# A change to a kernel

A Trainium2 kernel in Tile. Each change is traced through the code before it is run; then its result is given, and at the end why.

## The inputs

The reference program's inputs, by name, type and shape:

~~~text
x: float32 [625, 1024]
src: int32 [20000]
dst: int32 [20000]
edge_type_2: int32 [20000]
L0_gnn_ln_weight: float32 [1024]
L0_gnn_W_rel: float32 [2, 1024, 286]
L0_gnn_W_root: float32 [1024, 286]
L0_gnn_conv_bias: float32 [286]
L0_gnn_wo_weight: float32 [286, 1024]
L0_ffn_rW: float32 [1024, 8]
L0_ffn_rb: float32 [8]
L0_ffn_W1: float32 [8, 1024, 256]
L0_ffn_b1: float32 [8, 256]
L0_ffn_W2: float32 [8, 256, 1024]
L0_ffn_b2: float32 [8, 1024]
L0_ffn_sW1: float32 [2, 1024, 256]
L0_ffn_sb1: float32 [2, 256]
L0_ffn_sW2: float32 [2, 256, 1024]
L0_ffn_sb2: float32 [2, 1024]
~~~

## The kernel

This version passes the check below. Parts that the changes do not touch are left out, as marked.

~~~python
from contextlib import ExitStack
import concourse.bass as bass
import concourse.tile as tile
from concourse import mybir
from concourse._compat import with_exitstack
from concourse.masks import make_identity
F32 = mybir.dt.float32
F16 = mybir.dt.float16
BF16 = mybir.dt.bfloat16
I32 = mybir.dt.int32
I16 = mybir.dt.int16
AF = mybir.ActivationFunctionType
ALU = mybir.AluOpType
AX = mybir.AxisListType
N = 625
D = 1024
E = 20000
R = 2
F = 286
H = 256
NE = 8
NS = 2
TP = 125
NT = N // TP
KD = D // 128
EP = 125
EC = E // EP
WD = 64
NW = 10
ND = NW * WD
SH = 313
PACK = 4096
ROUND = 1.5 * 2.0**23
SLACK = 384
BAND = [
# ... lines 36 to 38 left out
QC = 32
NJ = 14
NM = 5
FK = 96
NFK = 3
HK = H // 128
LN_EPS = 1e-5
T5_EPS = 1e-6
# ... lines 47 to 70 left out
):
    nc = tc.nc
    const = ctx.enter_context(tc.tile_pool(name="const", bufs=1))
    big = ctx.enter_context(tc.tile_pool(name="big", bufs=1))
    small = ctx.enter_context(tc.tile_pool(name="small", bufs=3))
    rows = ctx.enter_context(tc.tile_pool(name="rows", bufs=3))
    wts = ctx.enter_context(tc.tile_pool(name="wts", bufs=2))
    psum = ctx.enter_context(tc.tile_pool(name="psum", bufs=1, space=bass.MemoryType.PSUM))
    def ps_acc(name):
        return psum.tile([128, 512], F32, tag="acc", name=name, bufs=5)
    def ps_mm(name):
        return psum.tile([128, 512], F32, tag="mm", name=name, bufs=3)
    def bcast_rows(v, parts):
        return bass.AP(tensor=v.tensor, offset=v.offset, ap=[[0, parts], [1, v.shape[0]]])
    src_i = const.tile([EP, EC], I32, name="src_i")
    dst_i = const.tile([EP, EC], I32, name="dst_i")
    ety_i = const.tile([EP, EC], I32, name="ety_i")
# ... lines 88 to 90 left out
    xh = big.tile([TP, NT, D], F32, name="xh")
    for t in range(NT):
        nc.sync.dma_start(xh[:, t, :], x[t * TP : (t + 1) * TP, :])
    NV = KD + (NS + NE) * HK
    vec = const.tile([NV, 128], F32, name="vec")
# ... lines 96 to 98 left out
    cb = const.tile([TP, F], F32, name="cb")
    nc.scalar.dma_start(cb, bcast_rows(conv_bias, TP))
    rb_t = const.tile([TP, NE], F32, name="rb_t")
    nc.scalar.dma_start(rb_t, bcast_rows(rb, TP))
    b2x = const.tile([NS + NE, D], F32, name="b2x")
    nc.scalar.dma_start(b2x[:NS], sb2)
    nc.scalar.dma_start(b2x[NS:], b2)
    rw_t = const.tile([128, KD, NE], F32, name="rw_t")
    nc.scalar.dma_start(rw_t, rW.rearrange("(k p) e -> p k e", p=128))
    gnn = ExitStack()
    gbig = gnn.enter_context(tc.tile_pool(name="gbig", bufs=1))
    oneh = gnn.enter_context(tc.tile_pool(name="oneh", bufs=5))
    grow = gnn.enter_context(tc.tile_pool(name="grow", bufs=2))
    wg = gbig.tile([128, KD, R + 1, F], F32, name="wg")
# ... lines 113 to 115 left out
    wo_t = gbig.tile([FK, NFK, D], F32, name="wo_t")
    FL = F - 2 * FK
# ... lines 118 to 121 left out
    def load_expert(i):
        w1 = wts.tile([128, KD, H], F32, tag="w1", name=f"w1_{i}")
        w2 = wts.tile([128, HK, D], F32, tag="w2", name=f"w2_{i}")
        nc.sync.dma_start(w1, experts[i][0].rearrange("(k p) h -> p k h", p=128))
        nc.sync.dma_start(w2, experts[i][1].rearrange("(k p) d -> p k d", p=128))
        loaded[i] = (w1, w2)
    KEYS = R * N
    iota = const.tile([128, KEYS], F16, name="iota")
    nc.gpsimd.iota(iota, pattern=[[1, KEYS]], base=0, channel_multiplier=0,
                   allow_small_or_imprecise_dtypes=True)
    ident = const.tile([128, 128], F32, name="ident")
    make_identity(nc, ident)
    lower = const.tile([TP, NE, NE], F32, name="lower")
# ... lines 135 to 137 left out
    srcf = const.tile([EP, EC], F32, name="srcf")
    nc.vector.tensor_copy(srcf, src_i)
    key = const.tile([EP, EC], F32, name="key")
    nc.vector.scalar_tensor_tensor(key, ety_i, float(N), dst_i, op0=ALU.mult, op1=ALU.add)
    def rsqrt(v, scale, eps, name):
        c = small.tile([TP, 4], F32, tag="rsq", name=name)
        nc.vector.tensor_scalar(c[:, 0:1], v, scale, eps, op0=ALU.mult, op1=ALU.add)
        nc.scalar.activation(c[:, 1:2], c[:, 0:1], AF.Sqrt)
        nc.vector.reciprocal(c[:, 2:3], c[:, 1:2])
        nc.vector.scalar_tensor_tensor(c[:, 3:4], c[:, 2:3], c[:, 0:1], c[:, 2:3],
                                       op0=ALU.mult, op1=ALU.mult)
        nc.vector.tensor_scalar(c[:, 3:4], c[:, 3:4], -0.5, 1.5, op0=ALU.mult, op1=ALU.add)
        r = small.tile([TP, 1], F32, tag="rsqo", name=name + "o")
        nc.vector.tensor_mul(r, c[:, 2:3], c[:, 3:4])
        return r
    def layernorm(row, h, name):
        st = small.tile([TP, 2, 6], F32, tag="st", name=name + "s")
        for s in range(2):
            nc.vector.bn_stats(st[:, s, :], row[:, s * 512 : (s + 1) * 512])
        mv = small.tile([TP, 2], F32, tag="mv", name=name + "m")
        nc.vector.bn_aggr(mv, st.rearrange("p a b -> p (a b)"))
        rstd = rsqrt(mv[:, 1:2], 1.0, LN_EPS, name + "r")
        nc.vector.tensor_scalar(h, row, mv[:, 0:1], rstd, op0=ALU.subtract, op1=ALU.mult)
    vT = const.tile([128, NV], F32, name="vT")
    def transpose_vec():
        p = ps_mm("p_vec")
        nc.tensor.transpose(p[:, :NV], vec, ident[:NV, :NV])
        nc.vector.tensor_copy(vT, p[:, :NV])
    hns = {}
    def norms(t):
        h = rows.tile([TP, D], F32, tag="h", name=f"h_{t}")
        layernorm(xh[:, t, :], h, f"ln1_{t}")
        hn = grow.tile([TP, D], F32, tag="hn", name=f"hn_{t}", bufs=1)
        ss = small.tile([TP, 1], F32, tag="ss", name=f"ss_{t}")
        nc.scalar.activation(hn, h, AF.Square, accum_out=ss)
        r2 = rsqrt(ss, 1.0 / D, T5_EPS, f"t5_{t}")
        nc.scalar.activation(hn, h, AF.Copy, scale=r2)
        nc.vector.tensor_add(xh[:, t, :], xh[:, t, :], h)
        hns[t] = hn
    nT = big.tile([128, KD, N], F32, tag="actT", name="nT")
    def to_columns(t, row, colT, scaled):
        for g in range(2):
            p = ps_mm(f"p_t{g}_{t}")
            pv = p[:, : 4 * TP].rearrange("p (k n) -> p k n", k=4)
            for k in range(4):
                at = (4 * g + k) * 128
                nc.tensor.transpose(pv[:, k, :], row[:, at : at + 128], ident[:TP, :TP])
            o = colT[:, 4 * g : 4 * g + 4, t * TP : (t + 1) * TP]
            if scaled:
                w = vT[:, 4 * g : 4 * g + 4][:, :, None].to_broadcast([128, 4, TP])
                nc.vector.tensor_mul(o, pv, w)
            else:
                nc.scalar.copy(o, pv)
    CT = gbig.tile([128, NM, KEYS], F32, name="CT")
    PASSES = [(0, 418), (418, 418), (836, KEYS - 836)]
    def count_pass(i, between):
        c0, cn = PASSES[i]
        accs = [ps_acc(f"cnt_{i}_{m}") for m in range(NM)]
        for c in range(EC):
            oh_s = oneh.tile([EP, NM * 128], F16, tag="oh_s", name=f"ohs_{i}_{c}")
            nc.vector.tensor_scalar(oh_s, iota[:EP, : NM * 128], srcf[:, c : c + 1], None,
                                    op0=ALU.is_equal)
            oh_k = oneh.tile([EP, 418], F16, tag="oh_k", name=f"ohk_{i}_{c}")
# ... lines 201 to 211 left out
    P = gbig.tile([128, NM, R, F + 1], F32, name="P")
    nc.gpsimd.memset(P[:, :, :, F : F + 1], 1.0)
    agg = gbig.tile([TP, NT, F], F32, name="agg")
    rows_of = [min(128, N - 128 * m) for m in range(NM)]
    def project():
        for m in range(NM):
            n = rows_of[m]
            for r in range(R):
                p = ps_mm(f"p_rel_{m}_{r}")
                for k in range(KD):
                    nc.tensor.matmul(p[:n, :F], nT[:, k, m * 128 : m * 128 + n], wg[:, k, r, :],
                                     start=(k == 0), stop=(k == KD - 1))
                nc.scalar.copy(P[:n, m, r, :F], p[:n, :F])
        for d in range(NT):
            p = ps_mm(f"p_root_{d}")
            for k in range(KD):
                nc.tensor.matmul(p[:TP, :F], nT[:, k, d * TP : (d + 1) * TP], wg[:, k, R, :],
                                 start=(k == 0), stop=(k == KD - 1))
            nc.vector.tensor_add(agg[:, d, :], p[:TP, :F], cb)
    def aggregate(d, r):
        p = ps_mm(f"p_agg_{d}_{r}")
        at = r * N + d * TP
        for m in range(NM):
            n = rows_of[m]
            nc.tensor.matmul(p[:TP, : F + 1], CT[:n, m, at : at + TP], P[:n, m, r, :],
                             start=(m == 0), stop=(m == NM - 1))
        inv = small.tile([TP, 2], F32, tag="inv", name=f"inv_{d}_{r}")
        nc.vector.tensor_scalar(inv[:, 0:1], p[:TP, F : F + 1], 1.0, None, op0=ALU.max)
        nc.vector.reciprocal(inv[:, 1:2], inv[:, 0:1])
        nc.vector.scalar_tensor_tensor(agg[:, d, :], p[:TP, :F], inv[:, 1:2], agg[:, d, :],
                                       op0=ALU.mult, op1=ALU.add)
    els = {}
    def elu(d):
        z = agg[:, d, :]
        lo = grow.tile([TP, F], F32, tag="lo", name=f"lo_{d}")
        nc.vector.tensor_scalar(lo, z, 0.0, None, op0=ALU.min)
        nc.scalar.activation(lo, lo, AF.Exp)
        el = grow.tile([TP, NFK * FK], F32, tag="el", name=f"el_{d}", bufs=3)
        nc.vector.memset(el[:, F:], 0.0)
        nc.vector.tensor_scalar(el[:, :F], z, 0.0, None, op0=ALU.max)
        nc.vector.scalar_tensor_tensor(el[:, :F], lo, -1.0, el[:, :F], op0=ALU.add, op1=ALU.add)
        els[d] = el
    h2s = {}
    def output_proj(d):
        p = ps_mm(f"p_elT_{d}")
        pv = p[:FK, : NFK * TP].rearrange("p (k n) -> p k n", k=NFK)
        for k in range(NFK):
            nc.tensor.transpose(pv[:, k, :], els[d][:, k * FK : (k + 1) * FK], ident[:TP, :TP])
        eT = grow.tile([FK, NFK, TP], F32, tag="eT", name=f"eT_{d}")
# ... lines 261 to 269 left out
        h2 = rows.tile([TP, D], F32, tag="h", name=f"h2_{d}")
        layernorm(xh[:, d, :], h2, f"ln2_{d}")
        h2s[d] = h2
    def between0(c):
        t, at = divmod(c, EC // NT)
        if at == 8:
            norms(t)
        if at == 24:
            if t == 0:
                transpose_vec()
            to_columns(t, hns[t], nT, True)
# ... lines 281 to 286 left out
    h2T = big.tile([128, KD, N], F32, tag="actT", name="h2T")
    gates = const.tile([TP, NT, NE], F32, name="gates")
    def gate(d):
        p = ps_mm(f"p_gate_{d}")
        for k in range(KD):
            nc.tensor.matmul(p[:TP, :NE], h2T[:, k, d * TP : (d + 1) * TP], rw_t[:, k, :],
                             start=(k == 0), stop=(k == KD - 1))
        nc.vector.tensor_add(gates[:, d, :], p[:TP, :NE], rb_t)
# ... lines 295 to 303 left out
    hid = ctx.enter_context(tc.tile_pool(name="hid", bufs=2))
    for d in range(NT):
        gate(d)
    w = const.tile([TP, NT, NS + NE], F32, name="w")
    wT = const.tile([NS + NE, N], F32, name="wT")
    def route():
# ... lines 310 to 312 left out
        above = const.tile(full, F32, name="above")
        equal = const.tile(full, F32, name="equal")
# ... lines 315 to 318 left out
        sel = const.tile([TP, NT, NE], F32, name="sel")
        nc.vector.tensor_reduce(sel, above, axis=AX.X, op=ALU.add)
        nc.vector.tensor_scalar(sel, sel, 1.5, None, op0=ALU.is_lt)
        top = const.tile([TP, NT], F32, name="top")
        nc.vector.tensor_reduce(top, gates, axis=AX.X, op=ALU.max)
        ex = const.tile([TP, NT, NE], F32, name="ex")
# ... lines 325 to 328 left out
        tot = const.tile([TP, NT], F32, name="tot")
        nc.vector.tensor_reduce(tot, ex, axis=AX.X, op=ALU.add)
        inv = const.tile([TP, NT], F32, name="tot_inv")
# ... lines 332 to 349 left out
    CUTS = ((0, 313), (313, N))
    def expert_in(i):
        w1, _ = loaded[i]
        hT = hid.tile([128, HK, N], F32, tag="hT", name=f"hT_{i}")
        for t in range(HK):
            b = KD + i * HK + t
            for a, z in CUTS:
                p = ps_mm(f"p_h_{i}_{t}_{a}")
                for k in range(KD):
                    nc.tensor.matmul(p[:, : z - a], w1[:, k, t * 128 : (t + 1) * 128],
                                     h2T[:, k, a:z], start=(k == 0), stop=(k == KD - 1))
                nc.scalar.activation(hT[:, t, a:z], p[:, : z - a], AF.Gelu, bias=vT[:, b : b + 1])
        hTs[i] = hT
# ... lines 363 to 410 left out
):
    nc = tc.nc
    def pool(stack, name, bufs=1, side="left", **kw):
        return stack.enter_context(tc.tile_pool(name=name, bufs=bufs, side=side,
                                                reuse_waits="tile", **kw))
    const = pool(ctx, "const")
    small = pool(ctx, "small", 3)
    psum = ctx.enter_context(tc.tile_pool(name="psum", bufs=1, space=bass.MemoryType.PSUM))
    dram = ctx.enter_context(tc.tile_pool(name="dram", bufs=1, space=bass.MemoryType.DRAM))
    h2d = dram.tile([N, D], F32, name="h2d")
    x1d = dram.tile([N, D], F32, name="x1d")
    ysd = dram.tile([NJ * 128, D], F32, name="ysd")
    def ps_acc(name):
        return psum.tile([128, 512], F32, tag="acc", name=name, bufs=5)
    def ps_mm(name):
        return psum.tile([128, 512], F32, tag="mm", name=name, bufs=3)
    def bcast_rows(v, parts):
        return bass.AP(tensor=v.tensor, offset=v.offset, ap=[[0, parts], [1, v.shape[0]]])
    gnn = ExitStack()
    gbig = pool(gnn, "gbig")
    gsum = pool(gnn, "gsum")
    rows = pool(gnn, "rows", NT)
    grow = pool(gnn, "grow", 2)
# ... lines 434 to 439 left out
    PARTS = (slice(0, 112), slice(112, TP))
    EH = EC // 2
    rows_i = {}
    for name, v, eng in (("dst", dst, nc.sync), ("ety", edge_type, nc.scalar), ("src", src, nc.scalar)):
        ti = fbig.tile([EH, 2 * EP], I32, name=f"{name}_i")
        eng.dma_start(ti, v.rearrange("(c p) -> c p", p=2 * EP))
        rows_i[name] = ti
    xh = gsum.tile([TP, NT, D], F32, name="xh")
    xr = x.rearrange("(t p) d -> p t d", p=TP)
    for ts in (slice(0, 2), slice(2, NT)):
        for r in PARTS:
            nc.sync.dma_start(xh[r, ts, :], xr[r, ts, :])
    wg = fbig.tile([128, KD, R + 1, F], F32, name="wg")
    for r in range(R):
        nc.sync.dma_start(wg[:, :, r, :], W_rel[r].rearrange("(k p) f -> p k f", p=128))
    nc.sync.dma_start(wg[:, :, R, :], W_root.rearrange("(k p) f -> p k f", p=128))
    ident = const.tile([128, 128], F32, name="ident")
    make_identity(nc, ident)
    KEYS = R * ND
    iota = fbig.tile([128, 128], F16, name="iota")
    nc.gpsimd.iota(iota, pattern=[[1, 128]], base=0, channel_multiplier=0,
                   allow_small_or_imprecise_dtypes=True)
    iotk = fbig.tile([128, KEYS], F16, name="iotk")
    nc.gpsimd.iota(iotk, pattern=[[WD, NW], [ND, R], [1, WD]], base=0, channel_multiplier=0,
                   allow_small_or_imprecise_dtypes=True)
    onec = const.tile([128, 1], F32, name="onec")
    nc.vector.memset(onec, 1.0)
    epsc = {}
    for i, eps in enumerate((LN_EPS, T5_EPS)):
        epsc[eps] = const.tile([TP, 1], F32, name=f"eps_{i}")
        nc.vector.memset(epsc[eps], eps)
    NV = KD + (NS + NE) * HK
    vec = fbig.tile([NV, 128], F32, name="vec")
    nc.gpsimd.dma_start(vec[:KD], ln_w.rearrange("(k p) -> k p", p=128))
    nc.gpsimd.dma_start(vec[KD : KD + NS * HK], sb1.rearrange("e (t p) -> (e t) p", p=128))
    nc.gpsimd.dma_start(vec[KD + NS * HK : NV], b1.rearrange("e (t p) -> (e t) p", p=128))
    cb = gbig.tile([TP, F], F32, name="cb")
    nc.gpsimd.dma_start(cb, bcast_rows(conv_bias, TP))
    rb_t = const.tile([128, 1], F32, name="rb_t")
    nc.vector.memset(rb_t, 0.0)
    for i in range(NT - 1):
        nc.gpsimd.dma_start(rb_t[QC * i : QC * i + NE], rb.rearrange("(e o) -> e o", o=1))
    b2x = gbig.tile([3 * QC, D], F32, name="b2x")
    nc.gpsimd.memset(b2x, 0.0)
    for i in range(9):
        at = i // 3 * QC + i % 3 * (NS + NE)
        nc.gpsimd.dma_start(b2x[at : at + NS], sb2)
        nc.gpsimd.dma_start(b2x[at + NS : at + NS + NE], b2)
    b23 = const.tile([3 * QC, D], BF16, name="b23")
    b2h = gbig.tile([3 * QC, D], BF16, name="b2h")
    def bias_parts():
        for j in range(3):
            nc.gpsimd.tensor_copy(b2h, b2x)
            nc.gpsimd.tensor_copy(b23[j * QC : (j + 1) * QC], b2h[j * QC : (j + 1) * QC])
            if j < 2:
                nc.gpsimd.tensor_sub(b2x, b2x, b2h)
    rw_t = const.tile([128, KD, QC], F32, name="rw_t")
    nc.vector.memset(rw_t[:, :, NE:], 0.0)
    nc.gpsimd.dma_start(rw_t[:, :, :NE], rW.rearrange("(k p) e -> p k e", p=128))
    wo_t = gbig.tile([FK, NFK, D], F32, name="wo_t")
    FL = F - 2 * FK
    nc.sync.dma_start(wo_t[:, :2, :], wo[: 2 * FK].rearrange("(t p) m -> p t m", p=FK))
    nc.sync.dma_start(wo_t[:FL, 2, :], wo[2 * FK :])
    SP_, KW_, VV_ = range(3)
    cols = fbig.tile([EP, 3, EC, 2], F16, name="cols")
    def edge_columns():
        rowf = fbig.tile([EH, 2, 2 * EP], F32, name="rowf")
        nc.vector.tensor_copy(rowf[:, 0], rows_i["src"])
        nc.vector.scalar_tensor_tensor(rowf[:, 1], rows_i["ety"], float(ND), rows_i["dst"],
                                       op0=ALU.mult, op1=ALU.add)
        p = ps_mm("p_edge")
        pv = p[:EP, : 2 * EC].rearrange("p (a j c) -> p a j c", a=2, j=2)
        for a in (0, 1):
            for j in range(2):
                nc.tensor.transpose(pv[:, a, j, :], rowf[:, a, j * EP : (j + 1) * EP], ident[:EH, :EH])
        wide = [EP, EH, 2, 2]
        def column(v):
            return v.rearrange("p (c j) b -> p c j b", j=2)
        def pairs(v):
            return v.rearrange("p j c -> p c j")[:, :, :, None].to_broadcast(wide)
        q = fbig.tile([EP, 3, 2, EH], F32, name="q")
        nc.vector.tensor_scalar(q[:, 0], pv[:, 0], -float(TP // 2), 1.0 / TP, op0=ALU.add, op1=ALU.mult)
        nc.vector.tensor_scalar(q[:, 1], q[:, 0], ROUND, -ROUND, op0=ALU.add, op1=ALU.add)
        nc.vector.scalar_tensor_tensor(q[:, 2], q[:, 1], -float(TP), pv[:, 0], op0=ALU.mult, op1=ALU.add)
        nc.vector.tensor_copy(column(cols[:, SP_]), pairs(q[:, 2]))
        nc.vector.tensor_scalar(column(cols[:, VV_].bitcast(I16)), pairs(q[:, 1]), 4096.0, 7168.0,
                                op0=ALU.mult, op1=ALU.add)
        nc.vector.tensor_copy(column(cols[:, KW_]), pairs(pv[:, 1]))
    flagf = const.tile([1, 2], F32, name="flagf")
    deg = const.tile([TP, R * NT], F32, name="deg")
    def check():
        p = ps_mm("p_deg")
        nc.tensor.matmul(p[:1, : R * NT], onec[:TP], deg, start=True, stop=True)
        nc.vector.tensor_reduce(flagf[:, 0:1], p[:1, : R * NT], axis=AX.X, op=ALU.add)
        nc.vector.tensor_scalar(flagf[:, 0:1], flagf[:, 0:1], float(E), None, op0=ALU.not_equal)
    def rsqrt(v, eps, name):
        c = small.tile([TP, 4], F32, tag="rsq", name=name)
        nc.scalar.activation(c[:, 3:4], v, AF.Sqrt, bias=epsc[eps])
        nc.vector.reciprocal(c[:, 0:1], c[:, 3:4])
        nc.vector.scalar_tensor_tensor(c[:, 1:2], v, eps, c[:, 0:1], op0=ALU.add, op1=ALU.mult)
        nc.vector.scalar_tensor_tensor(c[:, 2:3], c[:, 1:2], -0.5, c[:, 0:1],
                                       op0=ALU.mult, op1=ALU.mult)
        r = small.tile([TP, 1], F32, tag="rsqo", name=name + "o")
        nc.vector.scalar_tensor_tensor(r, c[:, 2:3], 1.5, c[:, 0:1], op0=ALU.add, op1=ALU.mult)
        return r
    def layernorm(row, h, name):
        st = small.tile([TP, 2, 6], F32, tag="st", name=name + "s")
        for s in range(2):
            nc.vector.bn_stats(st[:, s, :], row[:, s * 512 : (s + 1) * 512])
        mv = small.tile([TP, 2], F32, tag="mv", name=name + "m")
        nc.vector.bn_aggr(mv, st.rearrange("p a b -> p (a b)"))
        rstd = rsqrt(mv[:, 1:2], LN_EPS, name + "r")
        nc.vector.tensor_scalar(h, row, mv[:, 0:1], rstd, op0=ALU.subtract, op1=ALU.mult)
        return mv[:, 1:2], rstd
    vT = const.tile([128, NV], F32, name="vT")
    def transpose_vec():
        p = ps_mm("p_vec")
        nc.tensor.transpose(p[:, :NV], vec, ident[:NV, :NV])
        nc.vector.tensor_copy(vT, p[:, :NV])
    hs = {}
    r2 = const.tile([TP, 2, NT], F32, name="r2")
    def norms(t):
        h = rows.tile([TP, D], F32, tag="h", name=f"h_{t}")
        var, rstd = layernorm(xh[:, t, :], h, f"ln1_{t}")
        ms = small.tile([TP, 1], F32, tag="ms", name=f"ms_{t}")
        nc.vector.scalar_tensor_tensor(ms, var, rstd, rstd, op0=ALU.mult, op1=ALU.mult)
        r = rsqrt(ms, T5_EPS, f"t5_{t}")
        nc.vector.tensor_copy(r2[:, 0, t : t + 1], r)
        nc.vector.tensor_scalar(r2[:, 1, t : t + 1], r, 16.0 ** -t, None, op0=ALU.mult)
        hs[t] = h
    def add_h(t):
        nc.vector.tensor_add(xh[:, t, :], xh[:, t, :], hs[t])
    nT = fbig.tile([128, KD, N], F32, name="nT")
    def to_columns(t, row, colT, scaled):
        for g in range(2):
            p = ps_mm(f"p_t{g}_{t}")
            pv = p[:, : 4 * TP].rearrange("p (k n) -> p k n", k=4)
            for k in range(4):
                at = (4 * g + k) * 128
                nc.tensor.transpose(pv[:, k, :], row[:, at : at + 128], ident[:TP, :TP])
            o = colT[:, 4 * g : 4 * g + 4, t * TP : (t + 1) * TP]
            if scaled:
                for k in range(4):
                    at = 4 * g + k
                    nc.scalar.activation(o[:, k, :], pv[:, k, :], AF.Copy, scale=vT[:, at : at + 1])
            else:
                nc.scalar.copy(o, pv)
    CT = cbig.tile([TP, NT, KEYS], F32, name="CT")
    mask = const.tile([TP, NT], I32, name="mask")
    for m in range(NT):
        nc.gpsimd.memset(mask[:, m : m + 1], 15 << 4 * m)
    def count_out(w, acc):
        xi = crow.tile([TP, R * WD], I32, tag="xi", name=f"xi_{w}")
        nc.scalar.activation(xi, acc[:TP, : R * WD], AF.Copy, scale=256.0)
        five = [TP, NT, R * WD]
        ct = crow.tile(five, I32, tag="ct", name=f"ct_{w}")
        nc.vector.tensor_tensor(ct, xi[:, None, :].to_broadcast(five),
                                mask[:, :, None].to_broadcast(five), op=ALU.bitwise_and)
        for r in range(R):
            o = CT[:, :, r * ND + w * WD : r * ND + (w + 1) * WD]
            nc.scalar.copy(o, ct[:, :, r * WD : (r + 1) * WD])
    GROUP = 4
    groups = []
    for c in range(EC):
        if groups and len(groups[-1]) < GROUP and BAND[groups[-1][0]] == BAND[c]:
            groups[-1].append(c)
        else:
            groups.append([c])
    def count_windows(between):
        accs = {}
        for cs in groups:
            c0, g = cs[0], len(cs)
            lo, hi = BAND[c0]
            kn = (hi - lo + 1) * 128
            oh_s = oneh.tile([EP, GROUP, 128], F16, tag="oh_s", name=f"ohs_{c0}")
            oh_k = oneh.tile([EP, GROUP, 256], F16, tag="oh_k", name=f"ohk_{c0}")
            def both(what, n):
                return [EP, g, n // 2, 2], cols[:, what, c0 : c0 + g][:, :, None, :].to_broadcast([EP, g, n // 2, 2])
            def halves(v):
                return v.rearrange("p g (a b) -> p g a b", b=2)
            shape, key = both(SP_, 128)
            row = iota[:EP].rearrange("p (a b) -> p a b", b=2)
            os = halves(oh_s[:, :g, :])
            nc.vector.tensor_tensor(os, row[:, None].to_broadcast(shape), key, op=ALU.is_equal)
            nc.vector.tensor_tensor(os, os, both(VV_, 128)[1], op=ALU.mult)
            shape, key = both(KW_, kn)
            row = iotk[:EP, lo * 128 : lo * 128 + kn].rearrange("p (a b) -> p a b", b=2)
            nc.vector.tensor_tensor(halves(oh_k[:, :g, :kn]), row[:, None].to_broadcast(shape), key,
                                    op=ALU.is_equal)
            for i, c in enumerate(cs):
                for w in range(lo, hi + 1):
                    first = c == 0 or BAND[c - 1][1] < w
                    last = c == EC - 1 or BAND[c + 1][0] > w
                    if first:
                        accs[w] = ps_acc(f"cnt_{w}")
                    nc.tensor.matmul(accs[w][:, : R * WD], oh_s[:, i, :],
                                     oh_k[:, i, (w - lo) * 128 : (w - lo + 1) * 128],
                                     start=first, stop=last)
                    if last:
                        count_out(w, accs.pop(w))
                between(c)
    P = cbig.tile([TP, NT, R, F + 1], F32, name="P")
    for m in range(NT):
        nc.gpsimd.memset(P[:, m, :, F : F + 1], 16.0 ** -m)
    agg = gbig.tile([TP, NT, F], F32, name="agg")
    def project(i):
        m, r = divmod(i, R + 1)
        p = ps_acc(f"p_pr_{m}_{r}")
        for k in range(KD):
            nc.tensor.matmul(p[:TP, :F], nT[:, k, m * TP : (m + 1) * TP], wg[:, k, r, :],
                             start=(k == 0), stop=(k == KD - 1))
        if r < R:
            nc.scalar.activation(P[:, m, r, :F], p[:TP, :F], AF.Copy, scale=r2[:, 1, m : m + 1])
        else:
            nc.vector.scalar_tensor_tensor(agg[:, m, :], p[:TP, :F], r2[:, 0, m : m + 1], cb,
                                           op0=ALU.mult, op1=ALU.add)
    def aggregate(d, r):
        p = ps_mm(f"p_agg_{d}_{r}")
        at = r * ND + d * TP
        for m in range(NT):
            nc.tensor.matmul(p[:TP, : F + 1], CT[:, m, at : at + TP], P[:, m, r, :],
                             start=(m == 0), stop=(m == NT - 1))
        nc.scalar.copy(deg[:, R * d + r : R * d + r + 1], p[:TP, F : F + 1])
        inv = small.tile([TP, 2], F32, tag="inv", name=f"inv_{d}_{r}")
        nc.vector.tensor_scalar(inv[:, 0:1], p[:TP, F : F + 1], 1.0, None, op0=ALU.max)
        nc.vector.reciprocal(inv[:, 1:2], inv[:, 0:1])
        nc.vector.scalar_tensor_tensor(agg[:, d, :], p[:TP, :F], inv[:, 1:2], agg[:, d, :],
                                       op0=ALU.mult, op1=ALU.add)
    els = {}
    def elu(d):
        z = agg[:, d, :]
        lo = grow.tile([TP, F], F32, tag="lo", name=f"lo_{d}")
        nc.vector.tensor_scalar(lo, z, 0.0, None, op0=ALU.min)
        nc.scalar.activation(lo, lo, AF.Exp)
        el = grow.tile([TP, NFK * FK], F32, tag="el", name=f"el_{d}", bufs=2)
        nc.vector.memset(el[:, F:], 0.0)
        nc.vector.tensor_scalar(el[:, :F], z, 0.0, None, op0=ALU.max)
        nc.vector.scalar_tensor_tensor(el[:, :F], lo, -1.0, el[:, :F], op0=ALU.add, op1=ALU.add)
        els[d] = el
    eTs = {}
    def elu_columns(d):
        p = ps_mm(f"p_elT_{d}")
        pv = p[:FK, : NFK * TP].rearrange("p (k n) -> p k n", k=NFK)
        for k in range(NFK):
            nc.tensor.transpose(pv[:, k, :], els[d][:, k * FK : (k + 1) * FK], ident[:TP, :TP])
        eT = grow.tile([FK, NFK, TP], F32, tag="eT", name=f"eT_{d}", bufs=NT)
        nc.scalar.copy(eT, pv)
        eTs[d] = eT
    h2s = {}
    def output_proj(d):
        eT = eTs[d]
        for s in range(2):
            at = slice(s * 512, (s + 1) * 512)
            p = ps_acc(f"p_y_{d}_{s}")
            for k in range(NFK):
# ... lines 695 to 697 left out
            nc.vector.tensor_add(xh[:, d, at], xh[:, d, at], p[:TP, :])
        h2 = rows.tile([TP, D], F32, tag="h", name=f"h2_{d}")
        layernorm(xh[:, d, :], h2, f"ln2_{d}")
        h2s[d] = h2
        for g in PARTS:
            at = slice(d * TP + g.start, d * TP + g.stop)
            nc.gpsimd.dma_start(h2d[at, :], h2[g, :])
            nc.gpsimd.dma_start(x1d[at, :], xh[g, d, :])
    edge_columns()
    def between(c):
        t, at = divmod(c, 6)
        if t < NT and at == 0:
            norms(t)
        if t < NT and at == 4:
            if t == 0:
                transpose_vec()
            to_columns(t, hs[t], nT, True)
        t, at = divmod(c - 24, 6)
        if t >= 0 and at == 0 and t < NT * (R + 1):
            project(t)
        t, at = divmod(c - 60, 16)
        if t >= 0 and at == 0 and t < NT:
            add_h(t)
        t, at = divmod(c - 112, 12)
        if t >= 0 and at == 0 and t < NT - 1:
            for r in range(R):
                aggregate(t, r)
            elu(t)
        if t >= 1 and at == 0 and t - 1 < NT - 1:
            elu_columns(t - 1)
# ... lines 728 to 731 left out
    w1a = pool(in_w, "w1a", side="right").tile([128, NE, KD, H], F32, name="w1a")
    def load_w1(es):
        for e in es:
            nc.sync.dma_start(w1a[:, e], W1[e].rearrange("(k p) h -> p k h", p=128))
    load_w1(range(2))
    sh_in = ExitStack()
    for s in range(NT + 2):
        if s == 0:
            for r in range(R):
                aggregate(NT - 1, r)
            elu_columns(NT - 2)
            elu(NT - 1)
            check()
            cnts.close()
            shi = pool(sh_in, "shi", side="right")
            sw1 = shi.tile([128, NS, KD, H], F32, name="sw1")
            for i in range(NS):
                nc.sync.dma_start(sw1[:, i], sW1[i].rearrange("(k p) h -> p k h", p=128))
            load_w1(range(2, NE))
            h2T = shi.tile([128, KD, N], F32, name="h2T")
        if s < NT:
            output_proj(s)
        if s == 0:
            elu_columns(NT - 1)
        if 0 <= s - 2 < NT:
            to_columns(s - 2, h2s[s - 2], h2T, False)
    gnn.close()
    hid = pool(ctx, "hid")
    io = pool(ctx, "io", 3)
    w2a = pool(ctx, "w2a").tile([128, NE, HK, D], F32, name="w2a")
    for e in range(NE):
        nc.sync.dma_start(w2a[:, e], W2[e].rearrange("(k p) d -> p k d", p=128))
    CUTS = ((0, 313), (313, N))
    gT = hid.tile([128, 2, TP], F32, name="gT")
    gates = const.tile([TP, NT, NE], F32, name="gates")
    def gate():
        p = ps_mm("p_gate")
        for ts in (range(NT - 1), range(NT - 1, NT)):
            at = ts[0] // (NT - 1)
            for k in range(KD):
# ... lines 772 to 779 left out
        pv = p[:TP, : NT * QC].rearrange("p (t e) -> p t e", t=NT)
        nc.vector.tensor_copy(gates, pv[:, :, :NE])
    w = const.tile([TP, NT, NS + NE], F32, name="w")
    wT = hid.tile([3 * QC, N], BF16, name="wT")
    sel = const.tile([TP, NT, NE], F16, name="sel")
    wide = [TP, NT, NE]
    def route():
# ... lines 787 to 789 left out
        lower = const.tile([TP, NE, NE], F32, name="lower")
# ... lines 791 to 793 left out
        above = hid.tile(full, F32, name="above")
        equal = hid.tile(full, F32, name="equal")
# ... lines 796 to 799 left out
        cnt = const.tile(wide, F32, name="cnt")
        nc.vector.tensor_reduce(cnt, above, axis=AX.X, op=ALU.add)
        nc.vector.tensor_scalar(sel, cnt, 1.5, None, op0=ALU.is_lt)
        top = const.tile([TP, NT], F32, name="top")
        nc.vector.tensor_reduce(top, gates, axis=AX.X, op=ALU.max)
        ex = const.tile(wide, F32, name="ex")
# ... lines 806 to 808 left out
        tot = const.tile([TP, NT], F32, name="tot")
        nc.vector.tensor_reduce(tot, ex, axis=AX.X, op=ALU.add)
        inv = const.tile([TP, NT], F32, name="tot_inv")
# ... lines 812 to 814 left out
    shT = hid.tile([128, NS, HK, N], F32, name="shT")
    def shared_in(i, t):
        b = KD + i * HK + t
        for a, z in CUTS:
            p = ps_acc(f"p_sh_{i}_{t}_{a}")
            for k in range(KD):
                nc.tensor.matmul(p[:, : z - a], sw1[:, i, k, t * 128 : (t + 1) * 128],
                                 h2T[:, k, a:z], start=(k == 0), stop=(k == KD - 1))
            nc.scalar.activation(shT[:, i, t, a:z], p[:, : z - a], AF.Gelu, bias=vT[:, b : b + 1])
    idx = const.tile([TP, 2, NT], I32, name="idx")
    wab = const.tile([TP, 2, NT], F32, name="wab")
    tok = const.tile([128, NJ], I32, name="tok")
    ej = const.tile([1, NJ], I32, name="ej")
    def slots():
        below = const.tile([TP, TP], F16, name="below")
# ... lines 830 to 832 left out
        ones = const.tile([TP, TP], F16, name="ones")
# ... lines 834 to 846 left out
        ti = const.tile([TP, NE], I32, name="ti")
        nc.vector.tensor_scalar(ti, q[:TP, :NE], 127.0, None, op0=ALU.add)
        nc.vector.tensor_scalar(ti, ti, 7, None, op0=ALU.arith_shift_right)
        sc = const.tile([TP, 4, 2 * NE], F32, name="sc")
# ... lines 851 to 856 left out
        pos = const.tile(wide, F32, name="pos")
        nc.vector.scalar_tensor_tensor(pos, base[:, None, :].to_broadcast(wide), 128.0, rank,
                                       op0=ALU.mult, op1=ALU.add)
        m = const.tile([TP, 2, NT, NE], F32, name="m")
        nc.vector.scalar_tensor_tensor(m[:, 0], pos, -4096.0, sel, op0=ALU.add, op1=ALU.mult)
        nc.vector.tensor_mul(m[:, 1], pos, sel)
        ab = const.tile([TP, 2, NT], F32, name="ab")
# ... lines 864 to 870 left out
        full = const.tile([TP, 2, NT], I32, name="full")
        nc.vector.tensor_copy(full, ab)
        nc.vector.tensor_scalar(idx, ab, float(NJ * 128 - 1), None, op0=ALU.min)
        col = const.tile([TP, 2, NT], I32, name="col")
        nc.vector.tensor_scalar(col, full, 7, None, op0=ALU.arith_shift_right)
        nc.vector.tensor_scalar(full, full, 127, None, op0=ALU.bitwise_and)
        pc = const.tile([TP, 2, 2, NT], F16, name="pc")
        nc.vector.tensor_copy(pc[:, 0], full)
        nc.vector.tensor_copy(pc[:, 1], col)
        it = const.tile([TP, 128], F16, name="it")
        nc.gpsimd.iota(it, pattern=[[1, 128]], base=0, channel_multiplier=0,
                       allow_small_or_imprecise_dtypes=True)
        tid = const.tile([TP, NT], F16, name="tid")
        nc.gpsimd.iota(tid, pattern=[[TP, NT]], base=0, channel_multiplier=1,
                       allow_small_or_imprecise_dtypes=True)
        oh = hid.tile([TP, 2, NT, 128], F16, name="oh")
        oj = const.tile([TP, 2, NT, NJ], F16, name="oj")
# ... lines 888 to 900 left out
        ge = const.tile([1, NJ, NE], F32, name="ge")
        nc.vector.tensor_tensor(ge, end[:1, None, :].to_broadcast([1, NJ, NE]),
                                it[:1, :NJ][:, :, None].to_broadcast([1, NJ, NE]), op=ALU.is_le)
        gs = const.tile([1, NJ], F32, name="gs")
# ... lines 905 to 908 left out
    def weights_T():
        nc.vector.tensor_scalar(w[:, :, NS:], w[:, :, NS:], float(NS), None, op0=ALU.mult)
        NW_ = NS + NE
        part = hid.tile([TP, NT, 3 * QC], F32, name="part")
        nc.vector.memset(part, 0.0)
        near = const.tile([TP, NT, NW_], BF16, name="near")
# ... lines 915 to 935 left out
    hjT = mid.tile([128, NJ, HK, 128], F32, name="hjT")
# ... lines 937 to 942 left out
    def fetch(j):
        xs = io.tile([128, D], F32, tag="io", name=f"xs_{j}")
# ... lines 945 to 947 left out
        t_ = xt.tile([128, KD, 128], F32, tag="xsT", name=f"xsT_{j}")
# ... lines 949 to 960 left out
    def expert_in(j):
        p = ps_mm(f"p_h_{j}")
        for k in range(KD):
            nc.tensor.matmul(p[:, :H], xsT[j][:, k, :], w1a[:, bass.ds(e_of[j], 1), k, :],
                             start=(k == 0), stop=(k == KD - 1))
        h = xt.tile([128, H], F32, tag="hj", name=f"hj_{j}")
        nc.vector.tensor_copy(h, p[:, :H])
        p_hs[j] = h
    bT = vT[:, KD + NS * HK :].rearrange("p (e t) -> p e t", t=HK)
    def expert_mid(j):
        p = ps_mm(f"p_hT_{j}")
        for t in range(HK):
            nc.tensor.transpose(p[:, t * 128 : (t + 1) * 128], p_hs[j][:, t * 128 : (t + 1) * 128], ident)
        for t in range(HK):
            nc.scalar.activation(hjT[:, j, t, :], p[:, t * 128 : (t + 1) * 128], AF.Gelu,
                                 bias=bT[:, bass.ds(e_of[j], 1), t])
# ... lines 977 to 986 left out
    sw2 = late.tile([128, NS, HK, D], F32, name="sw2")
    for i in range(NS):
        nc.gpsimd.dma_start(sw2[:, i], sW2[i].rearrange("(k p) d -> p k d", p=128))
    x1 = late.tile([TP, NT, D], F32, name="x1")
# ... lines 991 to 993 left out
    for j in range(NJ):
        y = gat.tile([128, D], F32, tag="y", name=f"ys_{j}")
# ... lines 996 to 1006 left out
    for d in range(NT):
        for a in range(2):
            g = gat.tile([TP, D], F32, tag="g", bufs=6, name=f"g_{d}_{a}")
# ... lines 1010 to 1027 left out
def gnn_ffn_kernel(tc, *args):
    nc = tc.nc
    with tc.tile_pool(name="flags", bufs=1) as flags:
        flag = flags.tile([1, 1], I32, name="flag")
        sparse_kernel(tc, flag, *args)
        off = nc.values_load(flag, min_val=0, max_val=EC * 4 + 1)
        with tc.If(off > 0):
            dense_kernel(tc, *args)
_INS = [
# ... lines 1037 to 1040 left out
_OUTS = [((N, D), "float32")]
def kernel(**inputs):
# ... lines 1043 to 1048 left out
    arrays, args = {}, []
    for name in _INS:
        a = _np.ascontiguousarray(inputs[name])
        arrays[f"in_{name}_dram"] = a
        args.append(nc.dram_tensor(f"in_{name}_dram", a.shape, _mybir.dt.from_np(a.dtype), kind="ExternalInput").ap())
    for i, (shape, dtype) in enumerate(_OUTS):
        dt = _mybir.dt.from_np(_np.dtype(dtype))
        args.append(nc.dram_tensor(f"out_{i}_dram", shape, dt, kind="ExternalOutput").ap())
# ... lines 1057 to 1061 left out
~~~

## The check

Each version is built for the chip and then run in the instruction-level simulator with its race detector on. The run must end, and the outputs must be finite and agree with the reference within bounds. A version can fail by a data race, a semaphore race, a deadlock, NaN or inf, wrong values, a read of memory that it has not written, or a refusal by the build. The simulator fills memory that was never written with NaN and refuses most reads of bytes that still belong to an earlier tile. Tile gives a tile its slot at its first write; tiles of one tag take their slots in the order in which the code first writes them, while other ready work may be reordered; a deadlock over slots is found when the kernel is built.

## Change 1, to the kernel above

~~~diff
--- before.py
+++ after.py
@@ -440,19 +440,24 @@
     PARTS = (slice(0, 112), slice(112, TP))
     EH = EC // 2
     rows_i = {}
-    for name, v, eng in (("dst", dst, nc.sync), ("ety", edge_type, nc.scalar), ("src", src, nc.scalar)):
+    for name, v, eng in (("src", src, nc.sync), ("dst", dst, nc.scalar), ("ety", edge_type, nc.gpsimd)):
         ti = fbig.tile([EH, 2 * EP], I32, name=f"{name}_i")
         eng.dma_start(ti, v.rearrange("(c p) -> c p", p=2 * EP))
         rows_i[name] = ti
-    xh = gsum.tile([TP, NT, D], F32, name="xh")
-    xr = x.rearrange("(t p) d -> p t d", p=TP)
-    for ts in (slice(0, 2), slice(2, NT)):
-        for r in PARTS:
-            nc.sync.dma_start(xh[r, ts, :], xr[r, ts, :])
+    xh = gsum.tile([128, NT, D], F32, name="xh")
     wg = fbig.tile([128, KD, R + 1, F], F32, name="wg")
+    def load_x(t, n):
+        nc.sync.dma_start(xh[:, t : t + n, :], bass.AP(tensor=x.tensor, offset=x.offset + t * TP * D,
+                                                       ap=[[D, 128], [TP * D, n], [1, D]]))
+    def load_w(r, w):
+        nc.sync.dma_start(wg[:, :, r, :], w.rearrange("(k p) f -> p k f", p=128))
+    load_x(0, 2)
+    load_w(R, W_root)
+    load_x(2, 2)
+    for r in PARTS:
+        nc.sync.dma_start(xh[r, NT - 1, :], x[(NT - 1) * TP + r.start : (NT - 1) * TP + r.stop, :])
     for r in range(R):
-        nc.sync.dma_start(wg[:, :, r, :], W_rel[r].rearrange("(k p) f -> p k f", p=128))
-    nc.sync.dma_start(wg[:, :, R, :], W_root.rearrange("(k p) f -> p k f", p=128))
+        load_w(r, W_rel[r])
     ident = const.tile([128, 128], F32, name="ident")
     make_identity(nc, ident)
     KEYS = R * ND
@@ -532,15 +537,15 @@
         nc.tensor.matmul(p[:1, : R * NT], onec[:TP], deg, start=True, stop=True)
         nc.vector.tensor_reduce(flagf[:, 0:1], p[:1, : R * NT], axis=AX.X, op=ALU.add)
         nc.vector.tensor_scalar(flagf[:, 0:1], flagf[:, 0:1], float(E), None, op0=ALU.not_equal)
-    def rsqrt(v, eps, name):
-        c = small.tile([TP, 4], F32, tag="rsq", name=name)
-        nc.scalar.activation(c[:, 3:4], v, AF.Sqrt, bias=epsc[eps])
-        nc.vector.reciprocal(c[:, 0:1], c[:, 3:4])
-        nc.vector.scalar_tensor_tensor(c[:, 1:2], v, eps, c[:, 0:1], op0=ALU.add, op1=ALU.mult)
-        nc.vector.scalar_tensor_tensor(c[:, 2:3], c[:, 1:2], -0.5, c[:, 0:1],
-                                       op0=ALU.mult, op1=ALU.mult)
-        r = small.tile([TP, 1], F32, tag="rsqo", name=name + "o")
-        nc.vector.scalar_tensor_tensor(r, c[:, 2:3], 1.5, c[:, 0:1], op0=ALU.add, op1=ALU.mult)
+    def rsqrt(v, eps, name, n=1):
+        c = small.tile([TP, 4, NT], F32, tag="rsq", name=name)
+        c = [c[:, i, :n] for i in range(4)]
+        nc.scalar.activation(c[3], v, AF.Sqrt, bias=epsc[eps])
+        nc.vector.reciprocal(c[0], c[3])
+        nc.vector.scalar_tensor_tensor(c[1], v, eps, c[0], op0=ALU.add, op1=ALU.mult)
+        nc.vector.scalar_tensor_tensor(c[2], c[1], -0.5, c[0], op0=ALU.mult, op1=ALU.mult)
+        r = small.tile([TP, NT], F32, tag="rsqo", name=name + "o")[:, :n]
+        nc.vector.scalar_tensor_tensor(r, c[2], 1.5, c[0], op0=ALU.add, op1=ALU.mult)
         return r
     def layernorm(row, h, name):
         st = small.tile([TP, 2, 6], F32, tag="st", name=name + "s")
@@ -550,25 +555,41 @@
         nc.vector.bn_aggr(mv, st.rearrange("p a b -> p (a b)"))
         rstd = rsqrt(mv[:, 1:2], LN_EPS, name + "r")
         nc.vector.tensor_scalar(h, row, mv[:, 0:1], rstd, op0=ALU.subtract, op1=ALU.mult)
-        return mv[:, 1:2], rstd
     vT = const.tile([128, NV], F32, name="vT")
     def transpose_vec():
         p = ps_mm("p_vec")
         nc.tensor.transpose(p[:, :NV], vec, ident[:NV, :NV])
         nc.vector.tensor_copy(vT, p[:, :NV])
     hs = {}
-    r2 = const.tile([TP, 2, NT], F32, name="r2")
-    def norms(t):
+    mv = const.tile([TP, NT, 2], F32, name="mv1")
+    rstd = const.tile([TP, NT], F32, name="rstd")
+    sc2 = const.tile([TP, 2, NT], F32, name="sc2")
+    sixteenth = const.tile([TP, NT], F32, name="sixteenth")
+    for t in range(NT):
+        nc.gpsimd.memset(sixteenth[:, t : t + 1], 16.0 ** -t)
+    def stats(t):
+        st = small.tile([TP, 2, 6], F32, tag="st", name=f"st_{t}")
+        for s in range(2):
+            nc.vector.bn_stats(st[:, s, :], xh[:TP, t, s * 512 : (s + 1) * 512])
+        nc.vector.bn_aggr(mv[:, t, :], st.rearrange("p a b -> p (a b)"))
+        neg = small.tile([TP, 1], F32, tag="neg", name=f"neg_{t}")
+        nc.vector.tensor_scalar(neg, mv[:, t, 0:1], -1.0, None, op0=ALU.mult)
         h = rows.tile([TP, D], F32, tag="h", name=f"h_{t}")
-        var, rstd = layernorm(xh[:, t, :], h, f"ln1_{t}")
-        ms = small.tile([TP, 1], F32, tag="ms", name=f"ms_{t}")
-        nc.vector.scalar_tensor_tensor(ms, var, rstd, rstd, op0=ALU.mult, op1=ALU.mult)
-        r = rsqrt(ms, T5_EPS, f"t5_{t}")
-        nc.vector.tensor_copy(r2[:, 0, t : t + 1], r)
-        nc.vector.tensor_scalar(r2[:, 1, t : t + 1], r, 16.0 ** -t, None, op0=ALU.mult)
+        nc.scalar.activation(h, xh[:TP, t, :], AF.Identity, bias=neg)
         hs[t] = h
+    def scales(a, b):
+        n = b - a
+        var = mv[:, a:b, 1]
+        nc.vector.tensor_copy(rstd[:, a:b], rsqrt(var, LN_EPS, f"ln1_{a}", n))
+        ms = small.tile([TP, NT], F32, tag="ms", name=f"ms_{a}")
+        nc.vector.tensor_mul(ms[:, :n], var, rstd[:, a:b])
+        nc.vector.tensor_mul(ms[:, :n], ms[:, :n], rstd[:, a:b])
+        r = rsqrt(ms[:, :n], T5_EPS, f"t5_{a}", n)
+        nc.vector.tensor_mul(sc2[:, 0, a:b], r, rstd[:, a:b])
+        nc.vector.tensor_mul(sc2[:, 1, a:b], sc2[:, 0, a:b], sixteenth[:, a:b])
     def add_h(t):
-        nc.vector.tensor_add(xh[:, t, :], xh[:, t, :], hs[t])
+        nc.vector.scalar_tensor_tensor(xh[:TP, t, :], hs[t], rstd[:, t : t + 1], xh[:TP, t, :],
+                                       op0=ALU.mult, op1=ALU.add)
     nT = fbig.tile([128, KD, N], F32, name="nT")
     def to_columns(t, row, colT, scaled):
         for g in range(2):
@@ -578,10 +599,11 @@
                 at = (4 * g + k) * 128
                 nc.tensor.transpose(pv[:, k, :], row[:, at : at + 128], ident[:TP, :TP])
             o = colT[:, 4 * g : 4 * g + 4, t * TP : (t + 1) * TP]
-            if scaled:
+            if scaled and g:
+                nc.vector.tensor_mul(o, pv, vT[:, 4 : 8][:, :, None].to_broadcast([128, 4, TP]))
+            elif scaled:
                 for k in range(4):
-                    at = 4 * g + k
-                    nc.scalar.activation(o[:, k, :], pv[:, k, :], AF.Copy, scale=vT[:, at : at + 1])
+                    nc.scalar.activation(o[:, k, :], pv[:, k, :], AF.Copy, scale=vT[:, k : k + 1])
             else:
                 nc.scalar.copy(o, pv)
     CT = cbig.tile([TP, NT, KEYS], F32, name="CT")
@@ -643,15 +665,16 @@
         nc.gpsimd.memset(P[:, m, :, F : F + 1], 16.0 ** -m)
     agg = gbig.tile([TP, NT, F], F32, name="agg")
     def project(i):
-        m, r = divmod(i, R + 1)
+        r, m = divmod(i, NT)
+        r = (r - 1) % (R + 1)
         p = ps_acc(f"p_pr_{m}_{r}")
         for k in range(KD):
             nc.tensor.matmul(p[:TP, :F], nT[:, k, m * TP : (m + 1) * TP], wg[:, k, r, :],
                              start=(k == 0), stop=(k == KD - 1))
         if r < R:
-            nc.scalar.activation(P[:, m, r, :F], p[:TP, :F], AF.Copy, scale=r2[:, 1, m : m + 1])
+            nc.scalar.activation(P[:, m, r, :F], p[:TP, :F], AF.Copy, scale=sc2[:, 1, m : m + 1])
         else:
-            nc.vector.scalar_tensor_tensor(agg[:, m, :], p[:TP, :F], r2[:, 0, m : m + 1], cb,
+            nc.vector.scalar_tensor_tensor(agg[:, m, :], p[:TP, :F], sc2[:, 0, m : m + 1], cb,
                                            op0=ALU.mult, op1=ALU.add)
     def aggregate(d, r):
         p = ps_mm(f"p_agg_{d}_{r}")
@@ -695,36 +718,38 @@
                 n = FK if k < NFK - 1 else FL
                 nc.tensor.matmul(p[:TP, :], eT[:n, k, :], wo_t[:n, k, at],
                                  start=(k == 0), stop=(k == NFK - 1))
-            nc.vector.tensor_add(xh[:, d, at], xh[:, d, at], p[:TP, :])
+            nc.vector.tensor_add(xh[:TP, d, at], xh[:TP, d, at], p[:TP, :])
         h2 = rows.tile([TP, D], F32, tag="h", name=f"h2_{d}")
-        layernorm(xh[:, d, :], h2, f"ln2_{d}")
+        layernorm(xh[:TP, d, :], h2, f"ln2_{d}")
         h2s[d] = h2
         for g in PARTS:
             at = slice(d * TP + g.start, d * TP + g.stop)
             nc.gpsimd.dma_start(h2d[at, :], h2[g, :])
             nc.gpsimd.dma_start(x1d[at, :], xh[g, d, :])
     edge_columns()
+    after = {c: [] for c in range(EC)}
+    def at(c, f, *args):
+        after[c].append((f, args))
+    for t, (c0, c1) in enumerate(((0, 5), (1, 9), (10, 17), (14, 21), (18, 25))):
+        at(c0, stats, t)
+        at(c1, to_columns, t, None, nT, True)
+    at(4, transpose_vec)
+    at(11, scales, 0, 2)
+    at(23, scales, 2, NT)
+    for i, c in enumerate((10, 15, 18, 22, 26, *range(34, 114, 8))):
+        at(c, project, i)
+    for t in range(NT):
+        at(40 + 16 * t, add_h, t)
+    for d, cs in enumerate(((70, 110), (78, 114), (118, 126), (138, 144))):
+        for r in range(R):
+            at(cs[r], aggregate, d, r)
+        at(cs[1], elu, d)
+        at(cs[1] + 8, elu_columns, d)
     def between(c):
-        t, at = divmod(c, 6)
-        if t < NT and at == 0:
-            norms(t)
-        if t < NT and at == 4:
-            if t == 0:
-                transpose_vec()
-            to_columns(t, hs[t], nT, True)
-        t, at = divmod(c - 24, 6)
-        if t >= 0 and at == 0 and t < NT * (R + 1):
-            project(t)
-        t, at = divmod(c - 60, 16)
-        if t >= 0 and at == 0 and t < NT:
-            add_h(t)
-        t, at = divmod(c - 112, 12)
-        if t >= 0 and at == 0 and t < NT - 1:
-            for r in range(R):
-                aggregate(t, r)
-            elu(t)
-        if t >= 1 and at == 0 and t - 1 < NT - 1:
-            elu_columns(t - 1)
+        for f, args in after[c]:
+            if f is to_columns:
+                args = (args[0], hs[args[0]], *args[2:])
+            f(*args)
     bias_parts()
     count_windows(between)
     front.close()
@@ -739,7 +764,6 @@
         if s == 0:
             for r in range(R):
                 aggregate(NT - 1, r)
-            elu_columns(NT - 2)
             elu(NT - 1)
             check()
             cnts.close()
~~~

### Trace

1. The diff, hunk by hunk.
- Edge loads: src on sync, dst on scalar, ety on gpsimd.
- `xh` becomes `[128, NT, D]`; `load_x` reads 128 rows per block, and the last block comes by `PARTS`. `wg` is loaded root first.
- `rsqrt` takes `n` columns, with `rsq` as `[TP, 4, NT]` and `rsqo` as `[TP, NT]`.
- `norms` is split into `stats` (new tag `neg`, ScalarE Identity) and `scales`. New const tiles are `mv1`, `rstd`, `sc2`, `sixteenth`; `r2` is removed.
- `add_h` applies `rstd`.
- `to_columns` uses VectorE for g = 1.
- `project` runs relation-major, root first, and takes its scale from `sc2`.
- `output_proj` uses `xh[:TP]`.
- The `between` arithmetic becomes a table `after[c]`; `elu_columns(NT - 2)` is removed from the later loop.

2. Edge loads. Each tile is still `[80, 250]` I32, stored under the same keys, and `edge_columns` reads `rows_i["src"]`, `["ety"]`, `["dst"]`. Only the issuing engine moves, no cast is asked, and Tile supplies the semaphores. Closed by `rows_i[name] = ti`.

3. Does `load_x` run past x? `load_x(0, 2)` reads rows 0..127 and 125..252. `load_x(2, 2)` reads 250..377 and 375..502, under 625. Block 4 reads 500..611 and 612..624. Partitions 125..127 of blocks 0..3 hold the next block's first rows, and those of block 4 stay unwritten. Printed readers use `xh[:TP, ...]` or `xh[g, d, :]` with g ending at 125, so neither kind is read. The destination steps partitions in dim 0 only, as the Trainium skill's SBUF page requires. Bytes per partition do not change.

4. `rsqrt`. With n = 1, `c[i]` is `[TP, 1]`, and `layernorm` passes `mv[:, 1:2]`. With n = 2 or 3, `var = mv[:, a:b, 1]` is a strided `[TP, n]`. The chain writes c[3], c[0], c[1], c[2] before reading each. The growth is 64 bytes per `rsq` slot and none per `rsqo` slot (padded to 32 bytes before and after), three slots each. The local `mv` and `rstd` in `layernorm` hide the outer tiles. No fault appears.

5. `stats`. For t = 0, `bn_stats` fills both halves, `bn_aggr` writes `mv[:, 0, :]`, `neg` is written, and then Identity reads `neg` as a per-partition bias. `hs[0]` is the centred row. The scale applied later is r·rstd, and `add_h` multiplies by `rstd`, so the algebra agrees with the old normalised row.

6. Expanded `to_columns`: for g = 1 VectorE takes `pv` in PSUM and `vT[:, 4:8]` in SBUF, one PSUM tensor input, which the Trainium skill's PSUM page allows. `transpose_vec` is at c = 4 and the first `to_columns` at c = 5, so `vT` is written first. The `hs` lookup happens at call time, after `stats`: pairs (0,5), (1,9), (10,17), (14,21), (18,25).

7. Which projection runs when? `project` computes `r, m = divmod(i, NT)` and `r = (r - 1) % (R + 1)`. For i = 0..4 the first value is 0, so r = (-1) % 3 = 2 and m = i. These are the root projections. They are placed at c = 10, 15, 18, 22, 26. i = 5..9 gives r = 0 at 34..66, and i = 10..14 gives r = 1 at 74..106. Fifteen positions serve fifteen projections.

8. Are the inputs of i = 0 ready at c = 10? `nT` block 0 was written by `to_columns` at c = 5. `wg[:, :, 2, :]` is loaded before. r = 2 fails `if r < R`, so the else branch reads `sc2[:, 0, m : m + 1]` with m = 0. The writer of that column is `nc.vector.tensor_mul(sc2[:, 0, a:b], r, rstd[:, a:b])` in `scales(0, 2)`, registered by `at(11, scales, 0, 2)`.

9. Can c = 11 come before c = 10? `groups` is built by ascending c, `count_windows` walks them in order, and `between(c)` is called once per c inside the `for i, c in enumerate(cs)` loop. At c = 10 the list holds `stats(2)` then `project(0)`. `scales(0, 2)` is emitted one call later. The read of `sc2[:, 0, 0:1]` thus precedes every write of `sc2`; no earlier line, memset or otherwise, touches that new tile. Tile derives dependencies from the order of the code, so it sees a read followed by a write and would hold the write behind the read, not the reverse.

10. The second group. `project(1)` at c = 15 reads column 1, written at 11: in order. `project(2)` at 18 reads column 2 and `project(3)` at 22 reads column 3, while `at(23, scales, 2, NT)` writes columns 2..4. Both also read before the write. `project(4)` at 26 is after it. All ten relation projections, from c = 34, are after both calls. So three of five root projections use unwritten scale bytes.

11. Remaining schedule. `aggregate(0, 0)` at 70 follows relation 0's last projection at 66; `aggregate(0, 1)` at 110 follows 106. The `CT` columns for d depend on `BAND`, which is left out. `elu` at 110, 114, 126, 144 and `elu_columns` at 118, 122, 134, 152 keep at most two `el` live, matching `bufs=2`. `elu_columns(3)` at c = 152 is below 160, so removing the later `elu_columns(NT - 2)` loses nothing. `add_h` at 40..104 follows the scales.

12. Weighing. The loads, operand rules and slot use hold where printed. The certain fault is `project(0)` consuming `sc2[:, 0, 0:1]` at c = 10, one trip before its first write at c = 11, repeated for blocks 2 and 3. That is fixed by trace order and needs no unlucky schedule. If the read goes through it would bring NaN into `agg`; since the tile has never been written at that point, the forecast is that the check stops first on a read of unwritten memory.

Verdict before the run: it reads memory that it has not written, or goes out of bounds (chance of passing: 4 in 100).

### Result

The version read memory that it had not written, or went out of bounds.

~~~text
RuntimeError: Attempt to read data for sbuf tensor sc2_173 (id: 32) accessed memory that's uninitialized
~~~

## Trying a fix

Steps 8 to 10 found it: `sc2_173` is the tile `sc2`, read by `project(0)` at c = 10 before `scales(0, 2)` at 11, and by `project(2)` and `project(3)` before `scales(2, NT)` at 23. The number 173 and id 32 only identify the tile.

~~~diff
--- before.py
+++ after.py
@@ -735,6 +735,6 @@
         at(c1, to_columns, t, None, nT, True)
     at(4, transpose_vec)
-    at(11, scales, 0, 2)
-    at(23, scales, 2, NT)
+    at(10, scales, 0, 2)
+    at(18, scales, 2, NT)
     for i, c in enumerate((10, 15, 18, 22, 26, *range(34, 114, 8))):
         at(c, project, i)
~~~

Within one c, `after[c]` keeps registration order: `stats`, `scales`, `project`. At 10 both statistics 0 and 1 exist; at 18 `stats(4)` is emitted first, so columns 2 to 4 are complete before `project(2)`. No tile is added, and each call depends only on earlier ones. The remaining risk is a hidden second fault, likely in the early aggregations at 70 and 78, which rest on the unprinted `BAND`. Chance of passing: 88 in 100.

The patched version passed the check.

The passing run confirms the order of first writes; the version was not run on a chip. The patch cures the fault by moving two calls and keeps the split into `stats` and `scales`. It gives up trips between `stats(4)` and the batch that needs it, now both at 18. Moving `project(0)`, `project(2)` and `project(3)` later would also do. The forecast's remark on `BAND` was a guess at left-out lines; the run met no fault there.

## Why change 1 failed

Tile takes its dependencies from the order in which the code is traced: a read traced before a write is held ahead of it, so no semaphore can repair a producer that is called too late. Before the change `norms(t)` wrote its columns of `r2` at c = 6t, and the projections of block t began at 24 + 18t, so each read followed its write.

A chip would be harmed (not run): the root term of blocks 0, 2 and 3 would be scaled by whatever bytes SBUF held and carried into `agg` and the output.

The trace in hindsight. The trace's forecast was right. Step 8 decided it by pairing the reader with its writer, step 9 closed the way out by tracing `between`, and step 10 separated the early columns from those in time. Step 11 left the `CT` timing open because `BAND` is left out; the failing result does not settle that, but the patched version passed with the same `aggregate` positions. Step 2 says that only the issuing engine moves; the order of the three edge loads changes too, which has no part in the fault.

To carry over. When a change moves the calls that write or read a tile, as a new table of positions does here, list for each part of the tile that is read the position of its first write and its first read, and compare them. Where both fall on one position, compare the order of registration too.
